# A change to a kernel

A Trainium2 kernel in raw Bass for eight cores. Each change is traced through the code before it is run; then its result is given, and at the end why.

## The inputs

From the reference program:

~~~python
kernel_name = 'mk_recurrent_d1_jaxref_1024_2796e7'
def setup_inputs(seed: int = 0):
    np.random.seed(seed)
    _w = jnp.asarray
    def _L0_attn_setup():
        import jax, jax.numpy as jnp
        import numpy as np
        PALACE_N = 64
        PALACE_BLOCK = 8
        def _palace_base():
            pid = jnp.arange(PALACE_N) // PALACE_BLOCK
            intra = pid[:, None] == pid[None, :]
            return jnp.where(intra, 1.0, 0.5).astype(jnp.float32)
        def _get_mask(T, inter_palace_weight):
            base = _palace_base()
            ii = jnp.arange(T) % PALACE_N
            base_T = base[ii[:, None], ii[None, :]]
            intra = (base_T == 1.0).astype(jnp.float32)
            inter = (base_T < 1.0).astype(jnp.float32)
            return intra + jax.nn.sigmoid(inter_palace_weight) * inter
        key = jax.random.key(seed)
        ks = jax.random.split(key, 5)
        B, T, D = (4, 2048, 1024)
        x = jax.random.normal(ks[0], (B, T, D), dtype=jnp.float32)
        s = 1.0 / np.sqrt(D)
        Wq = jax.random.normal(ks[1], (D, D), dtype=jnp.float32) * s
        Wk = jax.random.normal(ks[2], (D, D), dtype=jnp.float32) * s
        Wv = jax.random.normal(ks[3], (D, D), dtype=jnp.float32) * s
        inter_palace_weight = jnp.float32(0.1)
        return {'x': x, 'Wq': Wq, 'Wk': Wk, 'Wv': Wv, 'inter_palace_weight': inter_palace_weight}
    _L0_attn_in = _L0_attn_setup()
    def _L0_ffn_setup():
        import jax, jax.numpy as jnp
        import numpy as np
        EPS = 1e-05
        def _quantize(W):
            gamma = jnp.mean(jnp.abs(W))
            return jnp.clip(jnp.round(W / (gamma + EPS)), -1.0, 1.0)
        key = jax.random.key(seed)
        k_x, k_w1, k_b1, k_w2, k_b2 = jax.random.split(key, 5)
        n_embd = 1024
        d_ff = 4 * n_embd
        B, S = (4, 4096)
        bound1 = 1.0 / np.sqrt(n_embd)
        bound2 = 1.0 / np.sqrt(d_ff)
        x = jax.random.normal(k_x, (B, S, n_embd), dtype=jnp.float32)
        W1 = jax.random.uniform(k_w1, (d_ff, n_embd), jnp.float32, -bound1, bound1)
        b1 = jax.random.uniform(k_b1, (d_ff,), jnp.float32, -bound1, bound1)
        W2 = jax.random.uniform(k_w2, (n_embd, d_ff), jnp.float32, -bound2, bound2)
        b2 = jax.random.uniform(k_b2, (n_embd,), jnp.float32, -bound2, bound2)
        return {'x': x, 'W1': W1, 'b1': b1, 'W2': W2, 'b2': b2}
    _L0_ffn_in = _L0_ffn_setup()
    _d = {
        "L0_attn_x": _L0_attn_in["x"],
        "L0_attn_Wq": _L0_attn_in["Wq"],
        "L0_attn_Wk": _L0_attn_in["Wk"],
        "L0_attn_Wv": _L0_attn_in["Wv"],
        "L0_attn_inter_palace_weight": _L0_attn_in["inter_palace_weight"],
        "L0_ffn_W1": _L0_ffn_in["W1"],
        "L0_ffn_b1": _L0_ffn_in["b1"],
        "L0_ffn_W2": _L0_ffn_in["W2"],
        "L0_ffn_b2": _L0_ffn_in["b2"],
    }
    _x0 = _d["L0_attn_x"]
    _d["L0_attn_x"] = jax.random.normal(jax.random.fold_in(jax.random.key(seed), 1), (8, 2048, 1024), dtype=_x0.dtype)
    del _x0
    return _d
~~~

## The kernel

This version passes the check below. Parts that the changes do not touch are left out, as marked.

~~~python
import contextlib
import numpy as np
import concourse.bass as bass
import concourse.mybir as mybir
from concourse.bass_utils import run_bass_kernel_spmd
F32 = mybir.dt.float32
BF16 = mybir.dt.bfloat16
AF = mybir.ActivationFunctionType
ALU = mybir.AluOpType
AX = mybir.AxisListType
T, D, F = 2048, 1024, 4096
H, HD = 16, 64
HP = H // 2
DC = D // 128
KC = T // 128
TS = T // 512
NQ = 4
FCQ = F // NQ // 128
NITP = HP * TS
NGR = NITP * KC // 2
NGAM = F * D // (128 * 2048)
ARENA = 209152
XR = 8
PR = 11
TR = 5
NRAW = 8
QR = 3
SR = 2
GR = 3
HR = 3
EARLY = 5
NWARM = 12
KX = 13
ER = 8
RR = 20
PRE = [("K", 0, 0), ("Q", 0), ("K", 0, 1), ("K", 0, 2)]
PRE_AT = dict(zip((7, 9, 11, 14), PRE))
FFN = []
for _q in range(NQ):
    FFN += [("F1", _q, fc, ts) for fc in range(FCQ) for ts in range(TS)]
    FFN += [("F2", _q, dc, ts) for dc in range(DC) for ts in range(TS)]
F_OF = {u: i for i, u in enumerate(FFN)}
THR_SLOT = (25, 65)
FFN_FROM = 29
NVIS = NGR // 4
def build_slots():
    slot = [None] * NGR
    for i in range(1, NITP):
        slot[8 * i - (6 if i <= 6 else 10)] = ("Q", i)
    for hp in range(1, HP):
        for ts, back in enumerate((17, 15, 12, 9)):
            assert slot[32 * hp - back] is None
            slot[32 * hp - back] = ("K", hp, ts)
    for k in range(2):
        assert slot[THR_SLOT[k]] is None
        slot[THR_SLOT[k]] = ("THR", k)
    free = [g for g in range(NGR) if slot[g] is None]
    vs = [("V0", KX), ("K", 0, TS - 1)] + [("V0", tc) for tc in range(KX + 1, KC)] + [("V", tc) for tc in range(KC)]
    fs = list(FFN)
    for g in free:
        if vs:
            slot[g] = vs.pop(0)
        elif g >= FFN_FROM:
            slot[g] = fs.pop(0)
    return slot, fs
SLOT, TAIL = build_slots()
UNITS = PRE + [u for u in SLOT if u is not None] + TAIL
NPRE = len(PRE)
NATT = len(UNITS) - len(TAIL)
U_OF = {u: i for i, u in enumerate(UNITS)}
LASTF2 = [("F2", NQ - 1, dc, ts) for dc in range(DC) for ts in range(TS)]
IN_PE = {u for n, u in enumerate(LASTF2) if n % 2 == 1 or n >= len(LASTF2) - 2}
def den_turn(v):
    return v < 2 * NRAW or (v % 2 == 0 and v // 2 > NRAW)
def plan_banks():
    bank, before = {}, {}
    for i, u in enumerate(PRE):
        bank[u], before[u] = 6 + i % 2, PRE[i - 2] if i >= 2 else None
    free = [(5, None), (bank[PRE[-2]], PRE[-2]), (bank[PRE[-1]], PRE[-1])]
    for g in range(NGR + 1):
        if g < NGR and SLOT[g] is not None:
            bank[SLOT[g]], before[SLOT[g]] = free.pop(0)
        if g >= 2 and SLOT[g - 2] is not None:
            free.append((bank[SLOT[g - 2]], SLOT[g - 2]))
        if g == NGR:
            free.append((bank[SLOT[g - 1]], SLOT[g - 1]))
        if g >= 4 and g % 4 == 0 and den_turn(g // 4 - 1):
            d = ("DEN", g // 4 - 1)
            bank[d], before[d] = free.pop(0)
            free.append((bank[d], d))
    d = ("DEN", NVIS)
    bank[d], before[d] = free.pop(0)
    free.append((bank[d], d))
    last = dict(free)
    for n, u in enumerate(TAIL):
        bank[u], before[u] = n % 8, TAIL[n - 8] if n >= 8 else last.get(n)
    return bank, before
BANK, BEFORE = plan_banks()
ON_ACT = {u for u in TAIL if u[0] == "F1"} | {u for u in PRE if u[0] == "K"} | IN_PE | {("Q", i) for i in range(NRAW + 2, NITP)}
EV_AT = {}
# ... lines 101 to 103 left out
    EV_AT[_u] = _n[_u in ON_ACT]
NQZ = len(FFN) // 4
LOOP_OF = {SLOT[g]: g + 2 for g in range(NGR) if SLOT[g] is not None}
THR_EV = [LOOP_OF["THR", k] for k in range(2)]
# ... lines 108 to 126 left out
QZ_AT, NQZ_ATT = plan_quantising()
def room(g):
    left = 56 if g >= 4 and g % 4 == 0 else 21
    if g >= 2 and SLOT[g - 2] is not None:
        left -= 14 if SLOT[g - 2][0] == "Q" else 7
    if g >= 8 and g % 8 == 0:
        left -= 18
    if g >= 8 and g % 8 == 6:
        left -= 10
    for n, part in QZ_AT.get(g, []):
        left -= 13 if part else 7
    return max(left, 0)
GAM_AT = {}
# ... lines 140 to 147 left out
AHEAD = NQZ - 7
def quant_after(f):
    if f % 4 == 1 and NQZ_ATT <= f // 4 + 2 < AHEAD:
        return f // 4 + 2
    if f % 4 == 3 and 4 * (AHEAD - 8) <= f < 4 * (AHEAD - 1):
        return AHEAD + f // 4 - (AHEAD - 8)
    return None
QZ_ORDER = list(range(NQZ_ATT)) + [quant_after(F_OF[u]) for u in TAIL if quant_after(F_OF[u]) is not None]
assert sorted(QZ_ORDER) == list(range(NQZ))
QZ_POS = {n: i for i, n in enumerate(QZ_ORDER)}
STAGE = []
# ... lines 159 to 166 left out
def perm_for(t):
    pid = (np.arange(t) % 64) // 8
    return np.argsort(pid, kind="stable")
def build_nc():
    nc = bass.Bass("TRN2", target_bir_lowering=False)
    xP = nc.dram_tensor("xP", [T, D], F32, kind="ExternalInput").ap()
    xT = nc.dram_tensor("xT", [D, T], F32, kind="ExternalInput").ap()
    wqd = nc.dram_tensor("wqb", [HP * 128, DC * 128], F32, kind="ExternalInput").ap()
    wkd = nc.dram_tensor("wkb", [HP * 128, DC * 128], F32, kind="ExternalInput").ap()
    wvd = nc.dram_tensor("wvb", [2 * 128, DC * 512], F32, kind="ExternalInput").ap()
    w1d = nc.dram_tensor("w1b", [F, D], F32, kind="ExternalInput").ap()
    w2d = nc.dram_tensor("w2b", [F, D], F32, kind="ExternalInput").ap()
    b1d = nc.dram_tensor("b1r", [128, F // 128], F32, kind="ExternalInput").ap()
    b2d = nc.dram_tensor("b2r", [128, DC], F32, kind="ExternalInput").ap()
    ipwd = nc.dram_tensor("ipw", [128, 1], F32, kind="ExternalInput").ap()
    idd = nc.dram_tensor("ident", [128, 128], BF16, kind="ExternalInput").ap()
    outT = nc.dram_tensor("outT", [D, T], F32, kind="ExternalOutput").ap()
    arena = nc.alloc_sbuf_tensor("arena", [128, ARENA], mybir.dt.uint8).ap()
    def at(off, cols, dtype):
        return arena[0:128, off:off + cols * (2 if dtype == BF16 else 4)].bitcast(dtype)
    vt = at(2 * T, HP * KC * 128, BF16)
    s_of = [at(2 * T * p, T, BF16) for p in range(HP)]
    o = 2 * T + 2 * HP * KC * 128
    o_xn = o
    xn = at(o, DC * T, BF16)
# ... lines 192 to 210 left out
    xr = [at(o_xr + 2048 * i if i < 4 else o_xn + 2048 * (i - 4), 512, F32) for i in range(RR)]
# ... lines 212 to 214 left out
    ot = [at(o_att + 2048 * i, 512, F32) for i in range(ER)]
    cb = [at(o_att + 2048 * (ER + i), 512, F32) for i in range(3)]
    gb = [at(o_att + 2048 * (ER + 3) + 1024 * i, 512, BF16) for i in range(2)]
# ... lines 218 to 234 left out
    ident = at(o, 128, BF16)
# ... lines 236 to 258 left out
    ltab = at(o, 1, F32)
    o += 32
    assert o <= ARENA, o
    PS = nc.alloc_psum_tensor("PS", [128, 4096], F32).ap()
    PSh = PS.bitcast(BF16)
    def bank(i):
        return PS[:, 512 * i:512 * (i + 1)]
    def gam_buffer(i):
        return (0, 3, 4, 1, 2, 5)[i % (GR + HR)] if i < NGAM else (i - NGAM) % GR
    GAM_IN = [[i for i in range(2 * NGAM) if gam_buffer(i) == r] for r in range(GR + HR)]
    def gam_turn(i):
        return GAM_IN[gam_buffer(i)].index(i)
    def turned(tc):
        b = 4 if tc == KC - 1 else tc % 2
        return PSh[:, 1024 * b:1024 * (b + 1)]
    def ternary(n):
        return wz[n % QR] if n < AHEAD else wa[n - AHEAD]
    def v_heads(half, kc):
        return vt.rearrange("p (h k c) -> p h k c", h=HP, k=KC)[:, 4 * half:4 * half + 4, kc, :]
    def t_at(g):
        return g - 8 * NRAW + 1
    def den_end(itp):
        return 8 * min(itp + 1, NRAW) + max(itp + 1 - NRAW, 0)
    def rcp_end(itp):
        return 2 * min(itp + 1, NRAW) + max(itp + 1 - NRAW, 0)
    def sums_in(g):
        return tt[(g // 4 % 3, 4, 3, 4)[g % 4]]
    es = contextlib.ExitStack()
    def sem(name):
        return es.enter_context(nc.semaphore(name))
# ... lines 289 to 295 left out
    d_xr = [sem(f"d_xr{i}") for i in range(RR)]
    d_out = [sem(f"d_out{i}") for i in range(ER)]
    p_tr, p_v, p_h, p_u = sem("p_tr"), sem("p_v"), sem("p_h"), sem("p_u")
    p_s, p_pv, p_d = sem("p_s"), sem("p_pv"), sem("p_d")
    a_sg, a_lnv, a_rs, a_xn, a_v = sem("a_sg"), sem("a_lnv"), sem("a_rs"), sem("a_xn"), sem("a_v")
    a_exp, a_ln, a_rc, a_u = sem("a_exp"), sem("a_ln"), sem("a_rc"), sem("a_u")
    a_n, a_dh = sem("a_n"), sem("a_dh")
    v_c, v_sg, v_st, v_mv, v_xh = sem("v_c"), sem("v_sg"), sem("v_st"), sem("v_mv"), sem("v_xh")
    v_u, v_s, v_t = sem("v_u"), sem("v_s"), sem("v_t")
    v_f, v_e, v_x, v_dc, v_d, v_rc = sem("v_f"), sem("v_e"), sem("v_x"), sem("v_dc"), sem("v_d"), sem("v_rc")
    v_gam, v_gs, v_thr, v_lt, v_qz = sem("v_gam"), sem("v_gs"), sem("v_thr"), sem("v_lt"), sem("v_qz")
    v_cb, v_o, a_si = sem("v_cb"), sem("v_o"), sem("a_si")
    def wait_out_of_psum(e, units):
        on_v = [EV_AT[u] for u in units if u not in ON_ACT]
        on_a = [EV_AT[u] for u in units if u in ON_ACT]
        if on_v:
            e.wait_ge(v_u, max(on_v))
        if on_a:
            e.wait_ge(a_u, max(on_a))
    def wait_bank(e, owner):
        if owner is None:
            return
        if owner[0] != "DEN":
            wait_out_of_psum(e, [owner])
        elif owner[1] >= 2 * NRAW:
            e.wait_ge(a_ln, owner[1] // 2)
        elif owner[1] % 2 == 0:
            e.wait_ge(a_dh, owner[1] // 2 + 1)
        else:
            e.wait_ge(v_dc, 2 * (owner[1] // 2) + 1)
    def sync_program(e):
        def weights_to_sum(i):
            src = (w1d if i < NGAM else w2d)[256 * (i % NGAM):256 * (i % NGAM + 1), :]
            r, turn = gam_buffer(i), gam_turn(i)
            if turn >= 1:
                e.wait_ge(v_gam, 2 * (GAM_IN[r][turn - 1] + 1))
            e.dma_start(out=gam[r][:], in_=src.rearrange("(b p) n -> p b n", p=128)).then_inc(d_gam[r], 16)
        for tc in range(KC):
            if tc == 2:
                e.wait_ge(d_w0[0], 16)
# ... lines 336 to 340 left out
            if tc == 0:
                e.dma_start(out=ident[:], in_=idd[:]).then_inc(d_id, 16)
            if tc == XR + 1:
                e.dma_start(out=ipwt[:], in_=ipwd[:]).then_inc(d_ipw, 16)
        weights_to_sum(0)
        for i in range(1, EARLY):
            e.wait_ge(v_xh, 8 + 2 * i)
            weights_to_sum(i)
        e.wait_ge(p_tr, KC)
        weights_to_sum(EARLY)
        e.dma_start(out=b1r[:], in_=b1d[:]).then_inc(d_b1, 16)
# ... lines 352 to 364 left out
    def gpsimd_program(e):
# ... lines 366 to 374 left out
        for hp in range(1, HP):
            e.wait_ge(p_u, U_OF[("K", hp - 1, TS - 1)] + 1)
            e.dma_start(out=wk[:], in_=wkd[hp * 128:(hp + 1) * 128, :]).then_inc(d_wk, 16)
            e.wait_ge(p_u, U_OF[("Q", hp * TS - 1)] + 1)
            e.dma_start(out=wq[:], in_=wqd[hp * 128:(hp + 1) * 128, :]).then_inc(d_wq, 16)
        e.wait_ge(v_s, NITP)
        for i, u in enumerate(LASTF2):
            dc, ts = u[2], u[3]
            if i == 4:
                e.wait_ge(p_u, U_OF[("F1", NQ - 1, FCQ - 1, TS - 1)] + 1)
            if i >= RR:
                e.wait_ge(v_o, i - RR + 1)
            e.dma_start(out=xr[i % RR][:], in_=xT[dc * 128:(dc + 1) * 128, ts * 512:(ts + 1) * 512]
                        ).then_inc(d_xr[i % RR], 16)
    def tensor_program(e):
        def begin(u):
            wait_bank(e, BEFORE[u])
            if u[0] == "V0":
                e.wait_ge(a_xn, u[1] + 1)
            elif u == ("K", 0, TS - 1):
                e.wait_ge(a_xn, KC)
            elif u[0] == "K" and u[2] == 0:
                e.wait_ge(d_wk, 16 * (u[1] + 1))
            elif u[0] == "Q" and u[1] % TS == 0:
                e.wait_ge(d_wq, 16 * (u[1] // TS + 1))
            elif u[0] == "V" and u[1] == 0:
                e.wait_ge(d_wv1, 16)
            elif u[0] == "THR":
                e.wait_ge(v_gs, u[1] + 1)
            elif u[0] == "F1" and u[3] == 0:
                e.wait_ge(v_qz, QZ_POS[F_OF[u] // 4] + 1)
            elif u[0] == "F2":
                qi, dc, ts = u[1], u[2], u[3]
                if ts == 0:
                    e.wait_ge(v_qz, QZ_POS[F_OF[u] // 4] + 1)
                if dc == 0:
                    wait_out_of_psum(e, [("F1", qi, fc, ts) for fc in range(FCQ)])
                if u in IN_PE:
                    wait_out_of_psum(e, [("F2", qi - 1, dc, ts)])
        def stationary(u, c):
            if u[0] in ("V0", "V"):
                return xn[:, c * T + u[1] * 128:c * T + (u[1] + 1) * 128]
            w = {"K": wk, "Q": wq}[u[0]] if u[0] in ("K", "Q") else ternary(F_OF[u] // 4)
            return w[:, c * 128:(c + 1) * 128]
        def moving(u, c):
            if u[0] in ("V0", "V"):
                return wv[u[0] == "V"][:, c * 512:(c + 1) * 512]
            ts = u[1] % TS if u[0] == "Q" else u[-1]
            return (h if u[0] == "F2" else xn)[:, c * T + ts * 512:c * T + (ts + 1) * 512]
        def unit(u):
            begin(u)
            out = bank(BANK[u])
            last = u in IN_PE
            if last:
                dc, ts = u[2], u[3]
                e.matmul(out, ident[:], y[:, dc * T + ts * 512:dc * T + (ts + 1) * 512],
                         start=True, stop=False)
            for c in range(8):
                mm = e.matmul(out, stationary(u, c), moving(u, c),
                              start=(c == 0 and not last), stop=(c == 7))
            mm.then_inc(p_u, 1)
        def row_half(u, hh, c):
            rows = slice(64 * hh, 64 * hh + 64)
            out = bank(BANK[u])
            if u[0] == "THR":
                if c == 7 * hh:
                    mm = e.matmul(out[:, 0:1], onesf[rows, :], gsum[u[1]][rows, :],
                                  start=(hh == 0), stop=(hh == 1), tile_position=(64 * hh, 0))
                    mm.then_inc(p_u if hh == 1 else p_h, 1)
                return
            mm = e.matmul(out, stationary(u, c)[rows, :], moving(u, c)[rows, :],
                          start=(hh == 0 and c == 0), stop=(hh == 1 and c == 7), tile_position=(64 * hh, 0))
            if hh == 0 and c == 7:
                mm.then_inc(p_h, 1)
            if hh == 1 and c == 7:
                mm.then_inc(p_u, 1)
        def slot(g, part):
            upper = SLOT[g] if g < NGR else None
            lower = SLOT[g - 1] if 1 <= g <= NGR else None
            older = SLOT[g - 2] if g >= 2 else None
            for i in range(4 * part, 4 * part + 4):
                if upper is not None:
                    if i == 0:
                        begin(upper)
                    row_half(upper, 0, i)
                if i == 0 and older is not None:
                    row_half(older, 1, 7)
                if i >= 1 and lower is not None:
                    if i == 1:
                        e.wait_ge(p_h, U_OF[lower] - NPRE + 1)
                    row_half(lower, 1, i - 1)
        def transposes(tc):
            e.wait_ge(v_xh, tc + 1)
            if tc >= 2:
                e.wait_ge(a_xn, tc - 1)
            for c in range(DC):
                mm = e.transpose(turned(tc)[:, 128 * c:128 * (c + 1)],
                                 xh[tc % 4][:, c * 128:(c + 1) * 128], ident[:])
            mm.then_inc(p_tr, 1)
        def keep_clock(n):
            for i in range(n):
                e.matmul(bank(4), tt[1][:, 0:128], tt[1][:, 512:1024], start=True, stop=True)
        def v_first(tc):
            e.wait_ge(a_xn, tc + 1)
            if tc >= 2:
                e.wait_ge(a_v, tc - 1)
            for c in range(DC):
                if tc == 0 and c % 2 == 0:
                    e.wait_ge(d_w0[c // 2], 16)
                mm = e.matmul(bank(2 + tc % 2), xn[:, c * T + tc * 128:c * T + (tc + 1) * 128],
                              wv[0][:, c * 512:(c + 1) * 512], start=(c == 0), stop=(c == DC - 1))
            mm.then_inc(p_v, 1)
        def scores(gi):
            itp, kc = gi // KC, gi % KC
            hp, qs, j = itp // TS, itp % TS, kc // 2
            if gi == 0:
                e.wait_ge(a_v, KX)
            if gi == 1:
                e.wait_ge(a_xn, KC - 1)
            if kc == 0:
                wait_out_of_psum(e, [("Q", itp)])
            if kc % 4 == 0 and qs == 0:
                wait_out_of_psum(e, [("K", hp, kc // 4)])
            if gi >= 2:
                e.wait_ge(a_exp, gi - 1)
            for hh in range(2):
                rows = slice(64 * hh, 64 * hh + 64)
                if j // 2 == qs:
                    rhs = qb[itp % 2].rearrange("p (b s c) -> p b s c", b=2, s=2)[rows, :, j % 2, :]
                else:
                    rhs = qb[itp % 2][rows, 256:768]
                mm = e.matmul(bank(2 - 2 * (kc % 2) + hh), kb[hp % 2][rows, kc * 128:(kc + 1) * 128], rhs,
                              start=True, stop=True, tile_position=(64 * hh, 0))
            mm.then_inc(p_s, 1)
        e.wait_ge(v_c, 4)
        e.wait_ge(d_id, 16)
        for tc in range(KC):
# ... lines 512 to 516 left out
            if tc < 3:
                v_first(tc)
                keep_clock(4)
            if 4 <= tc <= KX:
                v_first(tc - 1)
            if tc in PRE_AT:
                unit(PRE_AT[tc])
        def pv(v, chunks):
            itp = v // 2
            hp = itp // TS
            for gi in chunks:
                kc = gi % KC
                if kc == 0 and itp >= 1:
                    e.wait_ge(a_n, itp)
                if gi == 0:
                    e.wait_ge(a_xn, KC)
                if gi == NGR:
                    wait_out_of_psum(e, [("V", tc) for tc in range(KC)])
                e.wait_ge(a_exp, gi + 1)
                if KX <= gi < KC:
                    wait_out_of_psum(e, [("V0", gi)])
                for q in range(4):
                    col = 128 * (hp * KC + kc) + 32 * q
                    mm = e.matmul(bank(4)[32 * q:32 * q + 32, :], vt[:, col:col + 32],
                                  pt[gi % PR][:, 512 * (q // 2):512 * (q // 2) + 512],
                                  start=(kc == 0), stop=(kc == KC - 1), tile_position=(0, 32 * q))
                mm.then_inc(p_pv, 1)
        def den(v):
            out = bank(BANK["DEN", v])
            wait_bank(e, BEFORE["DEN", v])
            if v < 2 * NRAW:
                for i in range(4):
                    for q in range(4):
                        mm = e.matmul(out[32 * q:32 * q + 32, :], ones32[:],
                                      pt[(8 * v + 2 * i + q // 2) % PR][:, 512 * (q % 2):512 * (q % 2) + 512],
                                      start=(i == 0), stop=(i == 3), tile_position=(0, 32 * q))
                    mm.then_inc(p_d, 1)
            else:
                e.wait_ge(v_x, v // 2 - NRAW)
                for q in range(4):
                    mm = e.matmul(out[32 * q:32 * q + 32, :], ones32[:],
                                  sums_in(4 * (v - 2))[:, 512 * (q // 2):512 * (q // 2) + 512],
                                  start=True, stop=True, tile_position=(0, 32 * q))
                mm.then_inc(p_d, 1)
        def visit(v):
            pv(v, range(8 * v, 8 * v + 4))
            if den_turn(v):
                den(v)
            pv(v, range(8 * v + 4, 8 * v + 8))
        for g in range(NGR):
            if g >= 1:
                scores(2 * g)
            if g >= 5 and g % 4 == 1:
                visit(g // 4 - 1)
            if g >= 1:
                slot(g - 1, 1)
            scores(2 * g + 1)
            slot(g, 0)
        slot(NGR - 1, 1)
        slot(NGR, 0)
        slot(NGR, 1)
        slot(NGR + 1, 0)
        visit(NVIS - 1)
        den(NVIS)
        for n, u in enumerate(TAIL):
            if n == 0:
                e.wait_ge(a_exp, NITP * KC)
            if n == 4:
                e.wait_ge(a_n, NITP)
            unit(u)
    def scalar_program(e):
        def to_xn(tc):
            e.wait_ge(p_tr, tc + 1)
            e.activation(out=xn.rearrange("p (c t) -> p c t", c=DC)[:, :, tc * 128:(tc + 1) * 128],
                         in_=turned(tc).rearrange("p (c t) -> p c t", c=DC),
                         func=AF.Copy).then_inc(a_xn, 1)
        def to_vt(tc):
            e.wait_ge(p_v, tc + 1)
            e.activation(out=v_heads(0, tc), in_=bank(2 + tc % 2).rearrange("p (h c) -> p h c", h=4),
                         func=AF.Copy).then_inc(a_v, 1)
        def exps(gi):
            b = 1024 - 1024 * (gi % 2)
            e.wait_ge(p_s, gi + 1)
            if gi >= PR:
                e.wait_ge(p_pv, gi - PR + 1)
                old = (gi - PR) // 2
                if old < 8 * NRAW:
                    e.wait_ge(p_d, old + 1)
                else:
                    e.wait_ge(v_t, t_at(old))
            e.activation(out=pt[gi % PR][:], in_=PS[:, b:b + 1024], func=AF.Exp,
                         scale=0.125, bias=-4.0).then_inc(a_exp, 1)
        e.wait_ge(v_c, 1)
        e.activation(out=ltab[:], in_=epsT[:], func=AF.Ln)
        def inverse_deviation(tc):
            e.wait_ge(v_mv, tc + 1)
            e.activation(out=lnv[tc % 2][:], in_=bmv[tc % 4][:, 1:2], func=AF.Ln,
                         bias=epsT[:, 0:1]).then_inc(a_lnv, 1)
            e.wait_ge(a_lnv, tc + 1)
            if tc >= 4:
                e.wait_ge(v_xh, tc - 3)
            e.activation(out=rsd[tc % 4][:], in_=lnv[tc % 2][:], func=AF.Exp, scale=-0.5).then_inc(a_rs, 1)
        def keys(u):
            e.wait_ge(p_u, U_OF[u] + 1)
            e.activation(out=kb[0][:, 512 * u[2]:512 * u[2] + 512], in_=bank(BANK[u]), func=AF.Copy).then_inc(a_u, 1)
        for tc in range(3):
            inverse_deviation(tc)
            to_xn(tc)
        to_vt(0)
        inverse_deviation(3)
        for tc in range(3, KC):
            if tc + 1 < KC:
                inverse_deviation(tc + 1)
            if tc >= 4:
                to_xn(tc - 1)
            if tc < KX + 2:
                to_vt(tc - 2)
            if tc == XR:
                e.wait_ge(d_ipw, 16)
                e.activation(out=sge[:], in_=ipwt[:], func=AF.Exp, scale=-1.0).then_inc(a_sg, 1)
            if tc - 1 in PRE_AT and PRE_AT[tc - 1][0] == "K":
                keys(PRE_AT[tc - 1])
        exps(0)
        to_xn(KC - 1)
        def ln_den(itp):
            if itp < NRAW:
                e.wait_ge(v_d, itp + 1)
                e.activation(out=lnd[0:64, :], in_=lnd[0:64, :], func=AF.Ln).then_inc(a_ln, 1)
            else:
                e.wait_ge(p_d, den_end(itp))
                e.wait_ge(a_rc, rcp_end(itp - 1))
                e.activation(out=lnd[:], in_=bank(BANK["DEN", 2 * itp + 2]), func=AF.Ln).then_inc(a_ln, 1)
        def recip(itp):
            e.wait_ge(a_ln, itp + 1)
            if itp >= 1:
                e.wait_ge(v_s, itp)
            if itp < NRAW:
                for hh in range(2):
                    e.activation(out=rcp[64 * hh:64 * hh + 32, :], in_=lnd[32 * hh:32 * hh + 32, :], func=AF.Exp,
                                 scale=-1.0).then_inc(a_rc, 1)
            else:
                e.activation(out=rcp[:], in_=lnd[:], func=AF.Exp, scale=-1.0).then_inc(a_rc, 1)
        def queries(itp):
            src = bank(BANK["Q", itp])
            e.wait_ge(p_u, U_OF["Q", itp] + 1)
            e.wait_ge(p_s, (itp - 1) * KC)
            e.activation(out=qb[itp % 2][:, 256:768], in_=src, func=AF.Copy, scale=sig[:, 0:1])
            e.activation(out=qb[itp % 2].rearrange("p (a c) -> p a c", a=4)[:, 0:4:3, :],
                         in_=src.rearrange("p (a c) -> p a c", a=2), func=AF.Copy).then_inc(a_u, 1)
        def numerators(itp):
            e.wait_ge(p_pv, (itp + 1) * KC)
            if itp >= 2:
                e.wait_ge(v_s, itp - 1)
            e.activation(out=un[itp % 2][:], in_=bank(4), func=AF.Copy).then_inc(a_n, 1)
        def first_half_den(itp):
            e.wait_ge(p_d, 8 * itp + 4)
            if itp >= 1:
                e.wait_ge(v_d, itp)
            e.activation(out=dh[:], in_=bank(BANK["DEN", 2 * itp]), func=AF.Copy).then_inc(a_dh, 1)
        for gi in range(2 * NGR):
            if gi >= 1:
# ... lines 678 to 691 left out
        def send(n):
            dc, ts = LASTF2[n][2], LASTF2[n][3]
            e.wait_ge(v_o, n + 1)
            e.dma_start(out=outT[dc * 128:(dc + 1) * 128, ts * 512:(ts + 1) * 512],
                        in_=ot[n % ER][:]).then_inc(d_out[n % ER], 16)
        e.wait_ge(d_b1, 16)
        for u in TAIL:
            if u[0] == "F1":
                qi, fc, ts = u[1], u[2], u[3]
                e.wait_ge(p_u, U_OF[u] + 1)
                e.activation(out=h[:, fc * T + ts * 512:fc * T + (ts + 1) * 512], in_=bank(BANK[u]),
                             func=AF.Relu, bias=b1r[:, qi * FCQ + fc:qi * FCQ + fc + 1]).then_inc(a_u, 1)
            elif u in LASTF2:
                n = LASTF2.index(u)
                if u in IN_PE:
                    e.wait_ge(p_u, U_OF[u] + 1)
                else:
                    e.wait_ge(v_u, EV_AT[u])
                if n >= 2:
                    e.wait_ge(v_cb, n - 1)
                else:
                    e.wait_ge(v_s, NITP)
                e.activation(out=gb[n % 2][:], in_=bank(BANK[u]) if u in IN_PE else sm[n // 2 % 3],
                             func=AF.Silu).then_inc(a_u if u in IN_PE else a_si, 1)
                if n >= 3:
                    send(n - 3)
        for n in range(len(LASTF2) - 3, len(LASTF2)):
            send(n)
        for i in range(ER):
            e.wait_ge(d_out[i], 16 * (len(LASTF2) // ER))
    def vector_program(e):
        e.memset(epsT[:], 1e-5).then_inc(v_c, 1)
        e.memset(ones32[:], 1.0).then_inc(v_c, 1)
        e.memset(onesf[:], 1.0).then_inc(v_c, 1)
        e.memset(tt[1][:], 0.0).then_inc(v_c, 1)
        def stats(tc):
            e.wait_ge(d_x[tc % XR], 16 * (tc // XR + 1))
            for i in range(2):
                e.bn_stats(out=bst[tc % 2][:, 6 * i:6 * i + 6],
                           in_=xs[tc % XR][:, 512 * i:512 * i + 512]).then_inc(v_st, 1)
            e.wait_ge(v_st, 2 * tc + 2)
            if tc >= 4:
                e.wait_ge(a_lnv, tc - 3)
                e.wait_ge(v_xh, tc - 3)
            e.bn_aggr(out=bmv[tc % 4][:], in_=bst[tc % 2][:]).then_inc(v_mv, 1)
        def normalise(tc):
            e.wait_ge(a_rs, tc + 1)
            e.wait_ge(v_mv, tc + 1)
            if tc >= 4:
                e.wait_ge(p_tr, tc - 3)
            e.tensor_scalar(out=xh[tc % 4][:], in0=xs[tc % XR][:], scalar1=bmv[tc % 4][:, 0:1],
                            scalar2=rsd[tc % 4][:, 0:1], op0=ALU.subtract, op1=ALU.mult).then_inc(v_xh, 1)
        def out_of_psum(u):
            i = U_OF[u]
            src = bank(BANK[u])
            e.wait_ge(p_u, i + 1)
            if u[0] == "K":
                hp, ts = u[1], u[2]
                if hp >= 2:
                    e.wait_ge(p_s, (hp - 1) * TS * KC)
                e.tensor_copy(out=kb[hp % 2][:, ts * 512:(ts + 1) * 512], in_=src).then_inc(v_u, 1)
            elif u[0] == "Q":
                itp = u[1]
                if itp == 0:
                    e.wait_ge(v_sg, 2)
                if itp >= 2:
                    e.wait_ge(p_s, (itp - 1) * KC)
                e.tensor_single_scalar(out=qb[itp % 2][:, 256:768], in_=src, scalar=sig[:, 0:1], op=ALU.mult)
                e.tensor_copy(out=qb[itp % 2].rearrange("p (a c) -> p a c", a=4)[:, 0:4:3, :],
                              in_=src.rearrange("p (a c) -> p a c", a=2)).then_inc(v_u, 1)
            elif u[0] in ("V0", "V"):
                e.tensor_copy(out=v_heads(u[0] == "V", u[1]), in_=src.rearrange("p (h c) -> p h c", h=4)).then_inc(v_u, 1)
            elif u[0] == "THR":
                k = u[1]
                e.tensor_scalar(out=thr[k][:], in0=src[:, 0:1], scalar1=0.5 / (D * F), scalar2=0.5e-5,
                                op0=ALU.mult, op1=ALU.add).then_inc(v_u, 1)
                e.wait_ge(v_u, EV_AT[u])
                e.tensor_single_scalar(out=thrn[k][:], in_=thr[k][:], scalar=-1.0, op=ALU.mult).then_inc(v_thr, 1)
            elif u[0] == "F1":
                qi, fc, ts = u[1], u[2], u[3]
                if F_OF[u] == 0:
                    e.wait_ge(d_b1, 16)
                e.tensor_scalar(out=h[:, fc * T + ts * 512:fc * T + (ts + 1) * 512], in0=src,
                                scalar1=b1r[:, qi * FCQ + fc:qi * FCQ + fc + 1], scalar2=0.0,
                                op0=ALU.add, op1=ALU.max).then_inc(v_u, 1)
            else:
                qi, dc, ts = u[1], u[2], u[3]
                yt = y[:, dc * T + ts * 512:dc * T + (ts + 1) * 512]
                if qi == 0:
                    if (dc, ts) == (0, 0):
                        e.wait_ge(d_b2, 16)
                    e.tensor_single_scalar(out=yt, in_=src, scalar=b2r[:, dc:dc + 1], op=ALU.add).then_inc(v_u, 1)
                elif qi == NQ - 1:
                    n = LASTF2.index(u)
                    e.wait_ge(v_u, EV_AT[("F2", qi - 1, dc, ts)])
                    e.wait_ge(v_s, NITP)
                    if n >= 6:
                        e.wait_ge(a_si, n // 2 - 2)
                    e.tensor_tensor(out=sm[n // 2 % 3][:], in0=yt, in1=src, op=ALU.add).then_inc(v_u, 1)
                else:
                    e.wait_ge(v_u, EV_AT[("F2", qi - 1, dc, ts)])
                    e.tensor_tensor(out=yt, in0=yt, in1=src, op=ALU.add).then_inc(v_u, 1)
        def absolute_sum(i):
            blk, k = i // 2, i // (2 * NGAM)
            r = gam_buffer(blk)
            e.wait_ge(d_gam[r], 16 * (gam_turn(blk) + 1))
            e.tensor_reduce(out=gred[:, i:i + 1], in_=gam[r][:, 1024 * (i % 2):1024 * (i % 2) + 1024],
                            axis=AX.X, op=ALU.add, apply_absolute_value=True).then_inc(v_gam, 1)
            if i % (2 * NGAM) == 2 * NGAM - 1:
                e.wait_ge(v_gam, i + 1)
                e.tensor_reduce(out=gsum[k][:], in_=gred[:, 2 * k * NGAM:2 * (k + 1) * NGAM], axis=AX.X,
                                op=ALU.add).then_inc(v_gs, 1)
        def below(n):
            k = n // 8 % 2
            e.wait_ge(v_thr, k + 1)
            pos = QZ_POS[n]
            e.wait_ge(d_stg[pos % SR], 16 * (pos // SR + 1))
            if pos >= 1:
                e.wait_ge(v_qz, pos)
            e.tensor_single_scalar(out=lt[:], in_=stg[pos % SR][:], scalar=thrn[k][:, 0:1],
                                   op=ALU.is_lt).then_inc(v_lt, 1)
        def quantised(n):
            k = n // 8 % 2
            pos = QZ_POS[n]
            e.wait_ge(v_lt, pos + 1)
            if n >= AHEAD:
                e.wait_ge(v_s, NITP)
            elif n >= QR:
                e.wait_ge(p_u, U_OF[FFN[4 * (n - QR) + 3]] + 1)
            e.scalar_tensor_tensor(out=ternary(n)[:], in0=stg[pos % SR][:], scalar=thr[k][:, 0:1], in1=lt[:],
                                   op0=ALU.is_gt, op1=ALU.subtract).then_inc(v_qz, 1)
        def tile_sum(g):
# ... lines 824 to 834 left out
            e.tensor_tensor(out=sums_in(g)[:], in0=pt[(2 * g) % PR][:], in1=pt[(2 * g + 1) % PR][:],
                            op=ALU.add).then_inc(v_t, 1)
        def four_sum(g):
            e.wait_ge(v_t, t_at(g + 1))
            e.tensor_tensor(out=sums_in(g)[:], in0=sums_in(g)[:], in1=sums_in(g + 1)[:],
                            op=ALU.add).then_inc(v_f, 1)
        def eight_sum(g):
            e.wait_ge(v_f, (g - 8 * NRAW) // 2 + 2)
            e.tensor_tensor(out=sums_in(g)[:], in0=sums_in(g)[:], in1=sums_in(g + 2)[:],
                            op=ALU.add).then_inc(v_e, 1)
        def sixteen_sum(itp):
            e.wait_ge(v_e, 2 * (itp - NRAW) + 2)
            e.tensor_tensor(out=sums_in(8 * itp)[:], in0=sums_in(8 * itp)[:], in1=sums_in(8 * itp + 4)[:],
                            op=ALU.add).then_inc(v_x, 1)
        def denominators(itp):
            e.wait_ge(p_d, den_end(itp))
            e.wait_ge(a_dh, itp + 1)
            e.tensor_tensor(out=dh[:], in0=dh[:], in1=bank(BANK["DEN", 2 * itp + 1]), op=ALU.add).then_inc(v_dc, 1)
            e.wait_ge(v_dc, 2 * itp + 1)
            if itp >= 1:
                e.wait_ge(a_rc, 2 * itp)
            e.tensor_copy(out=lnd[0:64, :], in_=dh[64:128, :]).then_inc(v_dc, 1)
            e.wait_ge(v_dc, 2 * itp + 2)
            e.tensor_tensor(out=lnd[0:64, :], in0=lnd[0:64, :], in1=dh[0:64, :], op=ALU.add).then_inc(v_d, 1)
        def attended(itp):
            hp, qs = itp // TS, itp % TS
            e.wait_ge(a_rc, rcp_end(itp))
            if itp < NRAW:
                for hh in range(2):
                    e.tensor_copy(out=rcp[64 * hh + 32:64 * hh + 64, :],
                                  in_=rcp[64 * hh:64 * hh + 32, :]).then_inc(v_rc, 1)
                e.wait_ge(v_rc, 2 * itp + 2)
            e.wait_ge(a_n, itp + 1)
            e.tensor_tensor(out=s_of[hp][:, qs * 512:(qs + 1) * 512], in0=un[itp % 2][:],
                            in1=rcp[:], op=ALU.mult).then_inc(v_s, 1)
        def product(n):
            dc, ts = LASTF2[n][2], LASTF2[n][3]
            if LASTF2[n] in IN_PE:
                e.wait_ge(a_u, EV_AT[LASTF2[n]])
            else:
                e.wait_ge(a_si, n // 2 + 1)
            if n == 0:
                e.wait_ge(v_s, NITP)
            if n >= 3:
                e.wait_ge(v_o, n - 2)
            e.tensor_tensor(out=cb[n % 3][:], in0=gb[n % 2][:], in1=s_of[dc][:, ts * 512:(ts + 1) * 512],
                            op=ALU.mult).then_inc(v_cb, 1)
        def result(n):
            e.wait_ge(d_xr[n % RR], 16 * (n // RR + 1))
            if n >= ER:
                e.wait_ge(d_out[n % ER], 16 * (n // ER))
            e.wait_ge(v_cb, n + 1)
            e.tensor_tensor(out=ot[n % ER][:], in0=cb[n % 3][:], in1=xr[n % RR][:], op=ALU.add).then_inc(v_o, 1)
        stats(0)
        for tc in range(KC):
# ... lines 890 to 894 left out
            if tc == XR + 1:
                e.wait_ge(a_sg, 1)
                e.tensor_single_scalar(out=sgp[:], in_=sge[:], scalar=1.0, op=ALU.add).then_inc(v_sg, 1)
                e.wait_ge(v_sg, 1)
                e.reciprocal(out=sig[:], in_=sgp[:]).then_inc(v_sg, 1)
            if tc - 2 in PRE_AT and PRE_AT[tc - 2][0] == "Q":
                out_of_psum(PRE_AT[tc - 2])
        for g in range(NGR + 2):
# ... lines 903 to 922 left out
            for n, part in QZ_AT.get(g, []):
                if n < NQZ_ATT:
                    (quantised if part else below)(n)
        for n, u in enumerate(TAIL):
            if n == 4:
                attended(NITP - 1)
            if u not in ON_ACT:
                out_of_psum(u)
            if u in LASTF2:
                n = LASTF2.index(u)
                if n >= 1:
                    product(n - 1)
                if n >= 2:
                    result(n - 2)
            if quant_after(F_OF[u]) is not None:
                below(quant_after(F_OF[u]))
                quantised(quant_after(F_OF[u]))
        result(len(LASTF2) - 2)
        product(len(LASTF2) - 1)
        result(len(LASTF2) - 1)
    with nc.Block() as block:
        block.tensor(tensor_program)
        block.scalar(scalar_program)
        block.vector(vector_program)
        block.sync(sync_program)
        block.gpsimd(gpsimd_program)
    es.close()
    return nc
def _blocks(wT, rows, cols):
    k, n = wT.shape[0] // rows, wT.shape[1] // cols
    return np.ascontiguousarray(wT.reshape(k, rows, n, cols).transpose(2, 1, 0, 3)).reshape(n * rows, k * cols)
def _prep_inputs(x, Wq, Wk, Wv, ipw, W1, b1, W2, b2):
    import ml_dtypes
# ... lines 956 to 965 left out
    ident = np.eye(128, dtype=ml_dtypes.bfloat16)
# ... lines 967 to 973 left out
def kernel(L0_attn_x, L0_attn_Wq, L0_attn_Wk, L0_attn_Wv, L0_attn_inter_palace_weight,
           L0_ffn_W1, L0_ffn_b1, L0_ffn_W2, L0_ffn_b2):
    in_maps, perm = _prep_inputs(L0_attn_x, L0_attn_Wq, L0_attn_Wk, L0_attn_Wv,
                                 L0_attn_inter_palace_weight, L0_ffn_W1, L0_ffn_b1,
                                 L0_ffn_W2, L0_ffn_b2)
    nc = build_nc()
    B = len(in_maps)
    res = run_bass_kernel_spmd(nc, in_maps, core_ids=list(range(B)))
    out = np.empty((B, T, D), dtype=np.float32)
    for c in range(B):
        out[c][perm] = np.asarray(res.results[c]["outT"]).T
    return out
~~~

## The check

Each version is built for the chip and then run in the instruction-level simulator with its race detector on. The run must end, and the outputs must be finite and agree with the reference within bounds. A version can fail by a data race, a semaphore race, a deadlock, NaN or inf, wrong values, a read of memory that it has not written, or a refusal by the build. The simulator fills memory that was never written with NaN and refuses most reads of bytes that still belong to an earlier tile.

## Change 1, to the kernel above

~~~diff
--- before.py
+++ after.py
@@ -30,7 +30,7 @@
 HR = 3
 EARLY = 5
 NWARM = 12
-KX = 13
+KX = 15
 ER = 8
 RR = 20
 PRE = [("K", 0, 0), ("Q", 0), ("K", 0, 1), ("K", 0, 2)]
@@ -40,8 +40,8 @@
     FFN += [("F1", _q, fc, ts) for fc in range(FCQ) for ts in range(TS)]
     FFN += [("F2", _q, dc, ts) for dc in range(DC) for ts in range(TS)]
 F_OF = {u: i for i, u in enumerate(FFN)}
-THR_SLOT = (25, 65)
-FFN_FROM = 29
+THR_SLOT = (22, 65)
+FFN_FROM = 26
 NVIS = NGR // 4
 def build_slots():
     slot = [None] * NGR
@@ -55,7 +55,7 @@
         assert slot[THR_SLOT[k]] is None
         slot[THR_SLOT[k]] = ("THR", k)
     free = [g for g in range(NGR) if slot[g] is None]
-    vs = [("V0", KX), ("K", 0, TS - 1)] + [("V0", tc) for tc in range(KX + 1, KC)] + [("V", tc) for tc in range(KC)]
+    vs = [("V", 0), ("K", 0, TS - 1), ("V0", KX)] + [("V", tc) for tc in range(1, KC)]
     fs = list(FFN)
     for g in free:
         if vs:
@@ -76,7 +76,7 @@
     bank, before = {}, {}
     for i, u in enumerate(PRE):
         bank[u], before[u] = 6 + i % 2, PRE[i - 2] if i >= 2 else None
-    free = [(5, None), (bank[PRE[-2]], PRE[-2]), (bank[PRE[-1]], PRE[-1])]
+    free = [(bank[PRE[-2]], PRE[-2]), (bank[PRE[-1]], PRE[-1]), (5, ("VF", KX - 1))]
     for g in range(NGR + 1):
         if g < NGR and SLOT[g] is not None:
             bank[SLOT[g]], before[SLOT[g]] = free.pop(0)
@@ -268,6 +268,8 @@
     GAM_IN = [[i for i in range(2 * NGAM) if gam_buffer(i) == r] for r in range(GR + HR)]
     def gam_turn(i):
         return GAM_IN[gam_buffer(i)].index(i)
+    def v_bank(tc):
+        return bank(5 if tc == KX - 1 else 2 + tc % 2)
     def turned(tc):
         b = 4 if tc == KC - 1 else tc % 2
         return PSh[:, 1024 * b:1024 * (b + 1)]
@@ -315,7 +317,9 @@
     def wait_bank(e, owner):
         if owner is None:
             return
-        if owner[0] != "DEN":
+        if owner[0] == "VF":
+            e.wait_ge(a_v, owner[1] + 1)
+        elif owner[0] != "DEN":
             wait_out_of_psum(e, [owner])
         elif owner[1] >= 2 * NRAW:
             e.wait_ge(a_ln, owner[1] // 2)
@@ -424,6 +428,19 @@
         def unit(u):
             begin(u)
             out = bank(BANK[u])
+            if u == LASTF2[-1]:
+                dc, ts = u[2], u[3]
+                wait_out_of_psum(e, [TAIL[-5]])
+                for half in range(2):
+                    cols = slice(256 * half, 256 * half + 256)
+                    out = bank(BANK[TAIL[-5] if half else u])
+                    e.matmul(out[:, cols], ident[:], y[:, dc * T + ts * 512:dc * T + (ts + 1) * 512][:, cols],
+                             start=True, stop=False)
+                    for c in range(8):
+                        mm = e.matmul(out[:, cols], stationary(u, c), moving(u, c)[:, cols],
+                                      start=False, stop=(c == 7))
+                    mm.then_inc(p_u, 1)
+                return
             last = u in IN_PE
             if last:
                 dc, ts = u[2], u[3]
@@ -481,14 +498,14 @@
             for c in range(DC):
                 if tc == 0 and c % 2 == 0:
                     e.wait_ge(d_w0[c // 2], 16)
-                mm = e.matmul(bank(2 + tc % 2), xn[:, c * T + tc * 128:c * T + (tc + 1) * 128],
+                mm = e.matmul(v_bank(tc), xn[:, c * T + tc * 128:c * T + (tc + 1) * 128],
                               wv[0][:, c * 512:(c + 1) * 512], start=(c == 0), stop=(c == DC - 1))
             mm.then_inc(p_v, 1)
         def scores(gi):
             itp, kc = gi // KC, gi % KC
             hp, qs, j = itp // TS, itp % TS, kc // 2
             if gi == 0:
-                e.wait_ge(a_v, KX)
+                e.wait_ge(a_v, KX - 1)
             if gi == 1:
                 e.wait_ge(a_xn, KC - 1)
             if kc == 0:
@@ -533,6 +550,8 @@
                 if gi == NGR:
                     wait_out_of_psum(e, [("V", tc) for tc in range(KC)])
                 e.wait_ge(a_exp, gi + 1)
+                if gi == KX - 1:
+                    e.wait_ge(a_v, KX)
                 if KX <= gi < KC:
                     wait_out_of_psum(e, [("V0", gi)])
                 for q in range(4):
@@ -577,8 +596,9 @@
         slot(NGR, 1)
         slot(NGR + 1, 0)
         visit(NVIS - 1)
-        den(NVIS)
         for n, u in enumerate(TAIL):
+            if n == 2:
+                den(NVIS)
             if n == 0:
                 e.wait_ge(a_exp, NITP * KC)
             if n == 4:
@@ -592,7 +612,7 @@
                          func=AF.Copy).then_inc(a_xn, 1)
         def to_vt(tc):
             e.wait_ge(p_v, tc + 1)
-            e.activation(out=v_heads(0, tc), in_=bank(2 + tc % 2).rearrange("p (h c) -> p h c", h=4),
+            e.activation(out=v_heads(0, tc), in_=v_bank(tc).rearrange("p (h c) -> p h c", h=4),
                          func=AF.Copy).then_inc(a_v, 1)
         def exps(gi):
             b = 1024 - 1024 * (gi % 2)
@@ -629,7 +649,7 @@
                 inverse_deviation(tc + 1)
             if tc >= 4:
                 to_xn(tc - 1)
-            if tc < KX + 2:
+            if tc < KX + 1:
                 to_vt(tc - 2)
             if tc == XR:
                 e.wait_ge(d_ipw, 16)
@@ -638,6 +658,7 @@
                 keys(PRE_AT[tc - 1])
         exps(0)
         to_xn(KC - 1)
+        to_vt(KX - 1)
         def ln_den(itp):
             if itp < NRAW:
                 e.wait_ge(v_d, itp + 1)
@@ -703,6 +724,14 @@
                              func=AF.Relu, bias=b1r[:, qi * FCQ + fc:qi * FCQ + fc + 1]).then_inc(a_u, 1)
             elif u in LASTF2:
                 n = LASTF2.index(u)
+                if u == LASTF2[-1]:
+                    e.wait_ge(v_cb, n - 1)
+                    for half in range(2):
+                        cols = slice(256 * half, 256 * half + 256)
+                        e.wait_ge(p_u, U_OF[u] + 1 + half)
+                        e.activation(out=gb[n % 2][:, cols], in_=bank(BANK[TAIL[-5] if half else u])[:, cols],
+                                     func=AF.Silu).then_inc(a_u, 1)
+                    continue
                 if u in IN_PE:
                     e.wait_ge(p_u, U_OF[u] + 1)
                 else:
@@ -715,10 +744,17 @@
                              func=AF.Silu).then_inc(a_u if u in IN_PE else a_si, 1)
                 if n >= 3:
                     send(n - 3)
-        for n in range(len(LASTF2) - 3, len(LASTF2)):
+        for n in range(len(LASTF2) - 4, len(LASTF2) - 1):
             send(n)
+        for half in range(2):
+            cols = slice(256 * half, 256 * half + 256)
+            n = len(LASTF2) - 1
+            dc, ts = LASTF2[n][2], LASTF2[n][3]
+            e.wait_ge(v_o, n + 1 + half)
+            e.dma_start(out=outT[dc * 128:(dc + 1) * 128, ts * 512:(ts + 1) * 512][:, cols],
+                        in_=ot[n % ER][:, cols]).then_inc(d_out[n % ER], 16)
         for i in range(ER):
-            e.wait_ge(d_out[i], 16 * (len(LASTF2) // ER))
+            e.wait_ge(d_out[i], 16 * (len(LASTF2) // ER + (i == (len(LASTF2) - 1) % ER)))
     def vector_program(e):
         e.memset(epsT[:], 1e-5).then_inc(v_c, 1)
         e.memset(ones32[:], 1.0).then_inc(v_c, 1)
@@ -938,8 +974,19 @@
                 below(quant_after(F_OF[u]))
                 quantised(quant_after(F_OF[u]))
         result(len(LASTF2) - 2)
-        product(len(LASTF2) - 1)
-        result(len(LASTF2) - 1)
+        n = len(LASTF2) - 1
+        dc, ts = LASTF2[n][2], LASTF2[n][3]
+        e.wait_ge(d_xr[n % RR], 16 * (n // RR + 1))
+        e.wait_ge(d_out[n % ER], 16 * (n // ER))
+        e.wait_ge(v_o, n - 2)
+        for half in range(2):
+            cols = slice(256 * half, 256 * half + 256)
+            e.wait_ge(a_u, EV_AT[LASTF2[n]] + half)
+            e.tensor_tensor(out=cb[n % 3][:, cols], in0=gb[n % 2][:, cols],
+                            in1=s_of[dc][:, ts * 512:(ts + 1) * 512][:, cols], op=ALU.mult).then_inc(v_cb, 1)
+            e.wait_ge(v_cb, n + 1 + half)
+            e.tensor_tensor(out=ot[n % ER][:, cols], in0=cb[n % 3][:, cols], in1=xr[n % RR][:, cols],
+                            op=ALU.add).then_inc(v_o, 1)
     with nc.Block() as block:
         block.tensor(tensor_program)
         block.scalar(scalar_program)
~~~

### Trace

1. The hunks, in the diff's order.
 - `KX` 13→15: the number of V0 chunks done in the prologue.
 - `THR_SLOT` (22, 65) and `FFN_FROM` 26: slot positions.
 - `vs`: order now V 0, K(0,3), V0 15, V 1..15.
 - `plan_banks`: the starting free list is 6, 7, then 5 owned by `("VF", 14)`.
 - `v_bank`: prologue V 14 goes to bank 5. `wait_bank` gains the VF case on `a_v`.
 - `unit`: the last F2 unit is split into two column halves in two banks, with two `p_u` increments.
 - `v_first` and `to_vt` use `v_bank`; `scores` waits `a_v` 14; `pv` waits `a_v` 15 at chunk 14.
 - `den(NVIS)` moves to tail unit 2.
 - Scalar: `to_vt(14)` follows `to_xn(15)`. The final Silu, product, result and store run in halves on `gb`, `cb`, `ot`, `d_out[7]`.

2. Prologue V. `if 4 <= tc <= KX: v_first(tc - 1)` gives 3..14 after 0..2, so 15 chunks. Scalar runs `to_vt(0)`, then `tc < KX + 1` gives tc=3..15, hence `to_vt` 1..13, then `to_vt(14)` after the loop, so `a_v` reaches 15. `v_first(14)` waits `a_xn` 15 (`to_xn(14)`, loop tc=15) and `a_v` 13 (`to_vt(12)`, loop tc=14). Neither needs later PE work.

3. Does scores(0) overwrite unread V? It writes banks 2 and 3. Chunks 12 and 13 used them, and `a_v >= 14` means `to_vt(13)` has read them. Chunk 14 is in bank 5, so its late read is outside that pair. scores(1) writes banks 0 and 1, covered by `a_xn >= KC - 1`, since chunk 15 is turned in bank 4. Is there a cycle? `exps(0)` needs only scores(0), which needs `a_v` 14, all posted before it.

4. Bank 5. Slot 0 pops 6 and slot 1 pops 7; at g=2 the pop precedes the append, so Q 1 at slot 2 gets 5 with owner VF 14. `begin` waits `a_v >= 15`, which is `to_vt(14)`. No PRE unit uses bank 5. VF is consumed by that pop, so no other branch of `wait_bank` meets it. Chunk 14's `vt` bytes are read by `pv` at gi=14 behind `a_v >= KX`; chunk 15's at gi=15 behind `("V0", 15)`.

5. Slot table. Q takes 2, 10, 18, 26; K takes 15, 17, 20, 23; THR takes 22, which is free, and 65 is free. The free slots below 26 are 0, 1, 3–9, 11–14, 16, 19, 21, 24, 25: eighteen, and `vs` has 1+1+1+15 = 18. FFN thus starts at 27. V 0 at slot 0 reads `xn` tokens 0..127, finished long before, and `wv[1]` behind `d_wv1`. K(0,3) at slot 1 waits `a_xn` 16, which `to_xn(15)` supplies after `exps(0)`. scores(12), at g=6, waits for its evacuation, done by Vector at loop 3. The load of `wv[1]` is not printed; its wait is.

6. Tail length. FFN has 256 units; slots left are 256−31−28−2−18 = 177, so TAIL begins at FFN[177] (F2, quarter 2, dc 4, ts 1) and has 79 units. Is the QZ assertion disturbed? Before, TAIL began at FFN[175]. Units 175 and 176 have remainders 3 and 0: 176 gives nothing, and 175 lies below 4·(57−8) = 196. If `NQZ_ATT` is 46 both before and after, the tail therefore contributes the same quantisations, beginning with 46 from unit 177. `plan_quantising` is left out and would have to keep `NQZ_ATT` at least 46; an earlier threshold loosens it.

7. THR at slot 22. PE waits `v_gs >= 1` there, so Vector must finish 32 absolute sums without needing unit 21, whose second half follows that wait. `GAM_AT` is left out; nothing printed shows it late, and the sums' DMAs are themselves issued from early `v_xh` counts. This stays an unseen line. F1's writes to `h` come after THR, hence after every W1 sum.

8. `den(NVIS)` at n=2. Do tail units 0 and 1 wait on it? Their banks are 0 and 1, while rotation uses 5–7, so `last.get` yields None; `a_exp` is full. Unit 0 has ts=1 and unit 1 ts=2, so no `v_qz` wait. Den needs `v_x` for the last iteration and its bank's former owner, both from the attention loop. Vector's `attended(31)` sits at n=4 and needs evacuations 0..3 first; PE issues den before unit 2, so scalar's `ln_den(31)` can go. Tail unit 5, 6 or 7 in den's bank waits `a_ln`, after den in PE order. `cb`, `gb` and `wa` reuse is held by `v_s >= NITP`, which depends on den through `a_rc`.

9. Split final unit, n=78, bank 6. TAIL[-5] is n=74, bank 2, LASTF2[27], odd, hence in IN_PE and read by scalar. `wait_out_of_psum(e, [TAIL[-5]])` waits for that read. Could the second half's `start=True` clear the first half's bits? It is in bank 2, the first in bank 6, and the Trainium skill's PSUM page confines the clear to one bank. No tail unit after 74 falls in bank 2. Scalar reads bank 6 while PE writes bank 2, so no bank collision. `begin(u)` still covers bank 6 and `y`. The halves 256+256 cover all columns.

10. Counts at the end. `p_u` waits are U+1 and U+2, matching two increments. `a_u` reaches EV_AT and EV_AT+1; the unit is last on both. Silu waits `v_cb >= 30`: product(29), the prior reader of `gb[1]`. `product(30)` makes `v_cb` 31 and the halves make 32 and 33, matching n+1+half. `result(30)` makes `v_o` 31, then 32 and 33, which the two stores await. `cb[1]` was last read by result(28), `v_o` 29 = n−2.

11. Stores. The `continue` skips send(28); the later loop sends 28, 29, 30. `d_out[7]` receives n=7, 15, 23 and two halves: 5·16 = 80, and the wait is 16·(4+1). Two DMAs share the semaphore, which the DMA page warns of, yet only their full total is awaited. Vector's wait of 48 precedes either half's issue.

12. Weighing. No printed line leaves an access unordered or a count short. The riskiest new access is the second half's matmul into TAIL[-5]'s bank, closed by `wait_out_of_psum(e, [TAIL[-5]])`. What remains is the unprinted plan of absolute sums before slot 22 and the load of `wv[1]`. The forecast is a pass.

Verdict before the run: it passes the check (chance of passing: 77 in 100).

### Result

The version passed the check. It also gave the right result on a Trainium2 chip.

## Why change 1 passed

A near version failed with a data race:

~~~text
PsumBankConflict: PSUM bank conflict (core 0): Activation READ(PS) and the earlier PE WRITE(PS) both use PSUM bank 6, partitions 0-31, and nothing orders them: the earlier instruction is PE instruction #8470 and engine Activation is only synchronized with PE instructions through #8461.
Prior Instruction I-10474 :  PE Matmult out=[dt.float32@PS_set+3328:[[4096, 128], [1, 256]]] in=[dt.bfloat16@arena_set+94464:[[104576, 128], [1, 256]], dt.bfloat16@arena_set+61312:[[104576, 128], [1, 128]]] start_tensor_calc=False stop_tensor_calc=True tile_size=(128, 128) tile_position=(0, 0)  update:S[p_u]++1
[cut]
~~~

From that version to this one:

~~~diff
--- before.py
+++ after.py
@@ -431,6 +431,8 @@
             if u == LASTF2[-1]:
                 dc, ts = u[2], u[3]
+                wait_out_of_psum(e, [TAIL[-5]])
                 for half in range(2):
                     cols = slice(256 * half, 256 * half + 256)
+                    out = bank(BANK[TAIL[-5] if half else u])
                     e.matmul(out[:, cols], ident[:], y[:, dc * T + ts * 512:dc * T + (ts + 1) * 512][:, cols],
                              start=True, stop=False)
@@ -728,5 +730,5 @@
                         cols = slice(256 * half, 256 * half + 256)
                         e.wait_ge(p_u, U_OF[u] + 1 + half)
-                        e.activation(out=gb[n % 2][:, cols], in_=bank(BANK[u])[:, cols],
+                        e.activation(out=gb[n % 2][:, cols], in_=bank(BANK[TAIL[-5] if half else u])[:, cols],
                                      func=AF.Silu).then_inc(a_u, 1)
                     continue
~~~

The easiest place to break is the last F2 unit, split into two 256-column halves so that Scalar can take the first half while PE computes the second. The deciding rule is the Trainium skill's PSUM page: two engines may not touch one bank in the same quadrant at once, even at disjoint columns. `e.wait_ge(p_u, U_OF[u] + 1 + half)` orders the first Silu after the first half only, so nothing keeps its read apart from PE's writes of the second half.

The near version kept both halves in `BANK[u]`, which is 78 % 8 = 6. Its message names a PE write at `PS_set+3328`, which is 6·512 + 256, the second half. Activation was synchronized through #8461 while the matmul was #8470, nine instructions later: the identity matmul and eight accumulations of that half.

This version moves the second half to the bank of `TAIL[-5]`, 74 % 8 = 2, with `out = bank(BANK[TAIL[-5] if half else u])`, and Silu reads the same bank. `wait_out_of_psum(e, [TAIL[-5]])` makes PE wait until Scalar has read unit 74 out of bank 2. No later tail unit uses bank 2. What happens without that wait alone is not run, since the near version lacks the bank move too. The near version's chip run is not printed; the page measures such pairs as `PSUM_COLLISION`.

The trace in hindsight. The forecast was right. Step 9 decided it: it put the halves in banks 6 and 2, found the earlier read of bank 2 closed by `wait_out_of_psum(e, [TAIL[-5]])`, and noted that Scalar's bank 6 read meets PE's bank 2 write without collision. One clause of step 7 is too broad: it says that the sums' DMAs are issued from early `v_xh` counts, but only loads 1 to 4 are printed behind `v_xh`; load 5 waits for `p_tr` to reach `KC`, and the later ones are left out. Two doubts rested on left-out lines: step 7's `GAM_AT`, for the 32 absolute sums before slot 22, and the load of `wv[1]` in steps 5 and 12. Step 6 rested on `plan_quantising` too. The pass settles that none of the three broke this run.

To carry over. When a unit is split so that one engine reads the first part while PE still writes the second, check that the parts lie in different PSUM banks or different quadrants, since disjoint columns of one bank in the same quadrant still conflict. Then check that the borrowed bank's last reader is waited for.
